# A change to a kernel

A Trainium2 kernel in raw Bass. Each change is traced through the code before it is run; then its result is given, and at the end why.

## The inputs

From the reference program:

~~~python
kernel_name = 'mk_macaron_d2_jaxref_r8_f95d7f'
~~~

The reference program's inputs, by name, type and shape:

~~~text
L0_attn_x: float32 [32, 256, 128]
L0_attn_Wq: float32 [128, 128]
L0_attn_bq: float32 [128]
L0_attn_Wd: float32 [128, 32]
L0_attn_bd: float32 [32]
L0_attn_Wu: float32 [32, 256]
L0_attn_bu: float32 [256]
L0_attn_Wo: float32 [128, 128]
L0_attn_bo: float32 [128]
L0_ffn_weight: float32 [128, 128]
L0_ffn_aux_weight1: float32 [128, 128]
L0_ffn_aux_weight2: float32 [128, 128]
L0_ffn_bias: float32 [128]
L1_attn_Q: float32 [64, 128, 16]
L1_attn_K: float32 [64, 128, 16]
L1_attn_V: float32 [64, 128, 16]
L1_attn_W: float32 [128, 64, 16]
L1_ffn_w_freq_real: float32 [128, 128]
L1_ffn_w_freq_imag: float32 [128, 128]
L1_ffn_bias: float32 [128]
~~~

## The kernel

This version passes the check below. Parts that the changes do not touch are left out, as marked.

~~~python
import concourse.bass as bass
import numpy as np
from concourse import mybir
from contextlib import ExitStack
F32 = mybir.dt.float32
F32R = mybir.dt.float32r
BF16 = mybir.dt.bfloat16
ALU = mybir.AluOpType
ACT = mybir.ActivationFunctionType
AX = mybir.AxisListType
B, T, D = 32, 256, 128
P = 128
TILES = B * T // P
BT = T // P
G = 16
GT = TILES // G
GB = B // G
GW = GT * D
H0, R = 16, 32
E0 = D // H0
H, DQ, DV = 16, 64, 64
PAIRS = H // 2
EPS = 1e-5
Z_EPS = 1e-6
MASKED = -3.0e38
SCORE_SCALE = 1.0 / D
OUT_SCALE = 1.0 / H
LEAD = 5
class Count:
    def __init__(self, i, step=1, base=0):
        self.i, self.step, self.base = i, step, base
    def __add__(self, n):
        return Count(self.i, self.step, self.base + n)
    __radd__ = __add__
    def __sub__(self, n):
        return self + -n
    def __mul__(self, n):
        return Count(self.i, self.step * n, self.base * n)
    __rmul__ = __mul__
def count(n):
    return n.i * n.step + n.base if isinstance(n, Count) else n
def phases(eng, plan, early={}):
    def turn(stages, t):
        for lead, f in stages:
            if 0 <= t + lead < G:
                f(t + lead, (t + lead) % 2)
    last = (G - LEAD) // 2
    before = []
    for stages in plan:
        for t in range(-LEAD, 2):
            if t < 0:
                turn(before, G + t)
            if t in early and not before:
                early[t]()
            turn(stages, t)
        with eng.Fori(1, last) as i:
            for j in range(2):
                for lead, f in stages:
                    f(Count(i, 2, j + lead), (j + lead) % 2)
        for t in range(2 * last, G - LEAD):
            turn(stages, t)
        before = stages
    for t in range(G - LEAD, G):
        turn(before, t)
def batches(eng, batch):
    batch(0, 0, first=True)
    batch(1, 1)
    with eng.Fori(1, B // 2 - 1) as i:
        for j in range(2):
            batch(Count(i, 2, j), j)
    batch(B - 2, 0)
    batch(B - 1, 1, last=True)
def has_batch(b):
    return isinstance(b, Count) or b < B
def above_0(n):
    return isinstance(n, Count) or n > 0
def build(nc, x, Wq, bq, Wd, bd, Wu, bu, Wo, bo, W1, W2, W3, ffn_bias, Q, K, V, W, w_re, w_im, fft_bias, dft, out):
    ctx = ExitStack()
    with ctx:
        def sb(name, shape, dt=F32):
            return ctx.enter_context(nc.sbuf_tensor(name, shape, dt))
        def sem(name):
            return ctx.enter_context(nc.semaphore(name))
        x_all = sb("x_all", [P, TILES * D])
        ident = sb("ident", [P, P])
# ... lines 86 to 93 left out
        BQ, FFN_B, FFT_B, BO_B, KV_B = 0, D, 2 * D, 3 * D, 4 * D
        space = sb("space", [P, 2 * BT * H * DV + 2 * PAIRS * T])
# ... lines 96 to 125 left out
        x_hi = sb("x_hi", [P, 2, T], F32R); x_lo = sb("x_lo", [P, 2, T], F32R)
        qk_hi = sb("qk_hi", [P, 2, 2, T], F32R); qk_lo = sb("qk_lo", [P, 2, 2, T], F32R)
        neg_max = sb("neg_max", [P, 2, 4]); rsum = sb("rsum", [P, 2, 4]); rinv = sb("rinv", [P, 2, 4])
        pr = sb("pr", [P, 2, 2, 3, P])
        pT = sb("pT", [P, 2, 2, 3, P])
        vv = space[:, 0:2 * BT * H * DV].rearrange("p (r t n) -> p r t n", r=2, t=BT)
        yT = space[:, 2 * BT * H * DV:].rearrange("p (r a t) -> p r a t", r=2, a=PAIRS)
        ps = ctx.enter_context(nc.psum_tensor("ps", [P, 8, 512], F32))
        in_x = [sem(f"in_x{k}") for k in range(3)]; in_ffn = sem("in_ffn")
        in_small = sem("in_small"); in_bias = sem("in_bias"); in_qk = sem("in_qk"); in_vw = sem("in_vw")
# ... lines 136 to 150 left out
        pv_done = sem("pv_done"); y_ready = sem("y_ready")
# ... lines 152 to 157 left out
        FFN_LOADS, SMALL_LOADS, BIAS_LOADS = 3, 8, 5
        X_LOADS = (0, 2, 5, G)
        def xg(g, t=0, n=GT):
            return x_all[:, bass.ds(count(g * GW + t * D), n * D)]
        def xb(b, t=0, n=BT):
            return x_all[:, bass.ds(count(b * (BT * D) + t * D), n * D)]
        LIN_Q, LIN_KV, LIN_C, LIN_N, LIN_O = 1, 2, 4, 5, 7
        kv = ps[:, LIN_KV:LIN_KV + 2, :].rearrange("p b (t n) -> p (b t) n", n=2 * P)
        num_den = ps[:, LIN_N:LIN_N + 2, :].rearrange("p b (t n) -> p (b t) n", n=2 * P)
        BANK_OUT = 5
        V_BANKS, W_BANKS = (4, 7), (0, 6)
        BANK_QK, BANK_S, BANK_X, BANK_T = 0, 1, 5, 6
        FIRST_V_BANKS = (BANK_X, BANK_T, BANK_T + 1, BANK_X)
        y_bank = ps[:, BANK_T + 1, 512 - T:512]
        FFN1, LIN, FFN2, SPEC1 = range(4)
        SOFT = 4 * G
        ACT_TILES = {FFN1: 2, LIN: 2, FFN2: 2, SPEC1: 2}
        LN_TURN, W_TURN, ADD_TURN, V_TURN, Z_TURN = 1, 1, 4, 4, 5
        W_STEPS = ((0, 6), (6, 12), (12, 16))
        QK_SCALES = (SCORE_SCALE, 1.0)
        @block.sync
        def _(sp):
            def tiles_of(a, b0, b1):
                return a[b0:b1].rearrange("b (t p) d -> p (b t) d", p=P)
            for k, w in enumerate((W1, W2, W3)):
                sp.dma_start(w123_s[:, k, :], w).then_inc(in_ffn, 16)
            for loaded, g0, g1 in zip(in_x, X_LOADS, X_LOADS[1:]):
                if g0 == X_LOADS[2]:
                    for dst, src in ((bd_s[:], bd.unsqueeze(1)), (wd_s[:], Wd), (wu_s[:], Wu), (wq_s[:], Wq), (wo_s[:], Wo),
                                     (wre_s[:], w_re), (wim_s[:], w_im), (dft_s[:].rearrange("p a d -> p (a d)"), dft)):
                        sp.dma_start(dst, src).then_inc(in_small, 16)
                sp.dma_start(x_all[:, g0 * GW:g1 * GW].rearrange("p (t d) -> p t d", d=D), tiles_of(x, g0 * GB, g1 * GB)).then_inc(loaded, 16)
            sp.dma_start(q_raw, Q.rearrange("q d h -> q (d h)")).then_inc(in_qk, 16)
            sp.dma_start(k_raw, K.rearrange("q d h -> q (d h)")).then_inc(in_qk, 16)
            sp.dma_start(v_raw, V.rearrange("q d h -> q (d h)")).then_inc(in_vw, 16)
            sp.dma_start(w_raw, W.rearrange("d v h -> d (v h)")).then_inc(in_vw, 16)
            with sp.Fori(0, G) as i:
                g = Count(i)
                sp.wait_ge(out_ready, count(GB * g + GB))
                sp.dma_start(out[bass.ds(count(g * GB), GB)].rearrange("b (t p) d -> p (b t) d", p=P),
                             xg(g).rearrange("p (t d) -> p t d", d=D)).then_inc(out_done, 16)
            sp.wait_ge(out_done, 16 * G)
        @block.gpsimd
        def _(pool):
# ... lines 202 to 221 left out
            def inv_std(n, j, w):
                pool.wait_ge(mv_ready, count(n + 1))
                if above_0(n - 1):
                    pool.wait_ge(xn_ready, count(n - 1))
                if w == GT and above_0(n - 1):
                    pool.wait_ge(xn_act_ready, count(n - 1))
                if w == GT:
                    nc.gpsimd.tensor_tensor(neg_mean[:, j, :], mv[:, j, :, 0], minus_1[:], ALU.mult).then_inc(neg_mean_ready, 1)
                nc.gpsimd.tensor_tensor(veps[:, j, 0:w], mv[:, j, 0:w, 1], eps_t[:, 0:w], ALU.add).then_inc(pool_step, 1)
                pool.wait_ge(pool_step, count(n + (POOL0 + 1)))
                nc.gpsimd.tensor_tensor(rstd[:, j, 0:w], veps[:, j, 0:w], half_neg[:, 0:w], ALU.pow).then_inc(rstd_ready, 1)
                if w == GT:
                    pool.wait_ge(rstd_ready, count(n + 1))
                    pool.wait_ge(neg_mean_ready, count(n + 1))
                    nc.gpsimd.tensor_tensor(shift[:, j, :], neg_mean[:, j, :], rstd[:, j, :], ALU.mult).then_inc(shift_ready, 1)
            def g_inv_std(phase):
                return lambda g, j: inv_std(g + phase * G, j, GT)
            phases(pool, [[(5, g_inv_std(phase))] for phase in (FFN1, LIN, FFN2, SPEC1)])
            def scale_probs(n, j):
                pool.wait_ge(rinv_ready, count(n + 1))
                r = rinv[:, j, :].rearrange("p (h q) -> p h q", h=2)
                nc.gpsimd.tensor_tensor(pr[:, j, :, 0, :], pr[:, j, :, 0, :],
                                        r[:, :, 0:1].to_broadcast([P, 2, P]), ALU.mult)
                nc.gpsimd.tensor_tensor(pr[:, j, :, 1:3, :].rearrange("p h b k -> p h (b k)"),
                                        pr[:, j, :, 1:3, :].rearrange("p h b k -> p h (b k)"),
                                        r[:, :, 1:2].to_broadcast([P, 2, 2 * P]), ALU.mult).then_inc(pn_ready, 1)
            pool.wait_ge(in_vw, 32)
            nc.gpsimd.tensor_copy(w_heads.rearrange("d (h v) -> d h v", h=H),
                                  w_raw.rearrange("d (v h) -> d h v", h=H)).then_inc(w_heads_ready, 1)
            def z_inv_std(b):
                pool.wait_ge(z_mv_ready, count(b + 1))
                if above_0(b):
                    pool.wait_ge(z_xn_ready, count(b))
                nc.gpsimd.tensor_tensor(z_veps[:], z_mv[:, :, 1], eps_t[:, 0:BT], ALU.add).then_inc(z_veps_ready, 1)
                pool.wait_ge(z_veps_ready, count(b + 1))
                nc.gpsimd.tensor_tensor(z_rstd[:], z_veps[:], half_neg[:, 0:BT], ALU.pow).then_inc(z_rstd_ready, 1)
            inv_std(SOFT, 0, BT)
            inv_std(SOFT + 1, 1, BT)
            def batch(b, jb, first=False, last=False):
                for p in range(PAIRS):
                    scale_probs(b * PAIRS + p, p % 2)
                    if p == LN_TURN and has_batch(b + 2):
                        inv_std(b + (SOFT + 2), jb, BT)
                    if p == Z_TURN and not first:
                        z_inv_std(b - 1)
# ... lines 267 to 269 left out
        def _(dve):
# ... lines 271 to 273 left out
            def rowstep(ins):
                steps[0] += 1
                ins.then_inc(su_row, 1)
                dve.wait_ge(su_row, count(steps[0]))
# ... lines 278 to 321 left out
            def g_stats(phase):
                def f(g, j):
                    if phase == FFN1 and isinstance(g, int) and g in X_LOADS:
                        dve.wait_ge(in_x[X_LOADS.index(g)], 16)
                    stats(g + phase * G, lambda t: xg(g, t, 1), GT, j, 0 if phase == FFN1 else g + ((phase - 1) * G + 1))
                return f
            def g_norm(phase):
                return lambda g, j: normalise(g + phase * G, lambda t: xg(g, t, 1), GT - ACT_TILES[phase], j)
            def add_tanh(k):
                def f(g, j):
                    dve.wait_ge(th_ready, count(g + (k * G + 1)))
                    nc.vector.scalar_tensor_tensor(out=xg(g), in0=th[:, j, :], scalar=0.5, in1=xg(g),
                                                   op0=ALU.mult, op1=ALU.add).then_inc(x_ready, 1)
                return f
            def add_bank(done, base, bank):
                def f(g, j):
                    dve.wait_ge(done, count(g + (base + 1)))
                    nc.vector.tensor_tensor(xg(g), ps[:, bank(j), :], xg(g), ALU.add).then_inc(x_ready, 1)
                return f
# ... lines 341 to 377 left out
            def ln_soft_stats(b, j):
                stats(b + SOFT, lambda t: xb(b, t, 1), BT, j, 4 * G)
            def ln_soft_norm(b, j):
                normalise(b + SOFT, lambda t: xb(b, t, 1), BT, j)
            def x_low(b, j):
                dve.wait_ge(xhi_ready, count(b + 1))
                nc.vector.tensor_tensor(x_lo[:, j, :], ps[:, BANK_X, 0:T], x_hi[:, j, :].bitcast(F32), ALU.subtract).then_inc(xlo_ready, 1)
            def qk_low(n, j):
                dve.wait_ge(qkhi_ready, count(n + 1))
                if above_0(2 * n - 2):
                    dve.wait_ge(s_done, count(2 * n - 2))
                nc.vector.tensor_tensor(qk_lo[:, j].rearrange("p s k -> p (s k)"), ps[:, BANK_QK, :],
                                        qk_hi[:, j].rearrange("p s k -> p (s k)").bitcast(F32), ALU.subtract).then_inc(qklo_ready, 1)
            def mask_scores(n, j):
                if above_0(2 * n - 2):
                    dve.wait_ge(exp_ready, count(2 * n - 2))
                for h in range(2):
                    dve.wait_ge(s_done, count(2 * n + (1 + h)))
                    nc.vector.memset(pause[:, 2 * j + h:2 * j + h + 1], 0.0)
                    for qt in range(2):
                        w = (qt + 1) * P
                        o = ps[:, BANK_S + 2 * j + h, qt * P:qt * P + w]
                        last = nc.vector.tensor_tensor_reduce(o, o, mask[:, T - w:T], -1.0, -MASKED, ALU.add, ALU.min,
                                                              neg_max[:, j, 2 * h + qt:2 * h + qt + 1])
                    last.then_inc(max_ready, 1)
            def inv_sum(n, j):
                dve.wait_ge(exp_ready, count(2 * n + 2))
                if above_0(n - 1):
                    dve.wait_ge(pn_ready, count(n - 1))
                nc.vector.reciprocal(rinv[:, j, :], rsum[:, j, :]).then_inc(rinv_ready, 1)
            def probs_T(n, j):
                dve.wait_ge(pt_done, count(n + 1))
                if above_0(n - 1):
                    dve.wait_ge(pv_done, count(n - 1))
                nc.vector.tensor_copy(pT[:, j].rearrange("p h b q -> p (h b q)")[:, 0:512],
                                      ps[:, BANK_T, :]).then_inc(pTa_ready, 1)
            def add_z(b):
                dve.wait_ge(w_done, count(b + 1))
                nc.vector.tensor_tensor(xb(b), ps[:, BANK_X, 0:BT * D], xb(b), ALU.add).then_inc(x_ready, 1)
            def add_spectral(b, w_after):
                dve.wait_ge(w_done, count(w_after))
                nc.vector.tensor_tensor(xb(b), ps[:, BANK_X, BT * D:], xb(b), ALU.add).then_inc(out_ready, 1)
            def z_stats(b):
                dve.wait_ge(x_ready, count(b + (SOFT + 1)))
                nc.vector.memset(pause[:, 6:7], 0.0)
                for t in range(BT):
                    last = nc.vector.bn_stats(z_bst[:, t, :], xb(b, t, 1))
                last.then_inc(z_stats_done, 1)
                dve.wait_ge(z_stats_done, count(b + 1))
                nc.vector.memset(pause[:, 5:6], 0.0)
                for t in range(BT):
                    last = nc.vector.bn_aggr(z_mv[:, t, :], z_bst[:, t, :])
                last.then_inc(z_mv_ready, 1)
            def z_norm(b):
                dve.wait_ge(z_rstd_ready, count(b + 1))
                if above_0(b):
                    dve.wait_ge(z_tr_done, count(b))
                for t in range(BT):
                    last = nc.vector.tensor_scalar(z_xn[:, t * D:(t + 1) * D], xb(b, t, 1), z_mv[:, t, 0:1],
                                                   z_rstd[:, t:t + 1], ALU.subtract, ALU.mult)
                last.then_inc(z_xn_ready, 1)
# ... lines 439 to 445 left out
            def v_low():
                for i in range(2):
                    dve.wait_ge(su_hi, count(4 + i + 1))
                    nc.vector.tensor_tensor(v_lo[:, 512 * i:512 * i + 512], ps[:, V_BANKS[i], :],
                                            v_hi[:, 512 * i:512 * i + 512].bitcast(F32), ALU.subtract).then_inc(su_lo, 1)
# ... lines 451 to 457 left out
            qk_low(0, 0)
            qk_low(1, 1)
            mask_scores(0, 0)
            qk_low(2, 0)
            mask_scores(1, 1)
            def batch(b, jb, first=False, last=False):
                for p in range(PAIRS):
                    n, j = b * PAIRS + p, p % 2
                    if not (first and p == 0):
                        probs_T(n - 1, 1 - j)
                    inv_sum(n, j)
                    if p == LN_TURN and not last:
                        x_low(b + 1, 1 - jb)
                    if p == LN_TURN and has_batch(b + 2):
                        ln_soft_stats(b + 2, jb)
                    if p == LN_TURN + 2 and has_batch(b + 2):
                        ln_soft_norm(b + 2, jb)
                    if p == ADD_TURN and not first:
                        add_z(b - 1)
                        if above_0(b - 1):
                            add_spectral(b - 2, b)
                    if p == Z_TURN and not first:
                        z_stats(b - 1)
                    if p == Z_TURN + 1 and not first:
                        z_norm(b - 1)
                    if not (last and p >= PAIRS - 3):
                        qk_low(n + 3, 1 - j)
                    if not (last and p >= PAIRS - 2):
                        mask_scores(n + 2, j)
            batches(dve, batch)
            probs_T(B * PAIRS - 1, 1)
            add_z(B - 1)
            add_spectral(B - 2, B)
            z_stats(B - 1)
            z_norm(B - 1)
            add_spectral(B - 1, B + 1)
        @block.scalar
        def _(act):
            for done, dst, src in ((in_bias, rows[:, FFN_B:FFN_B + D], ffn_bias.unsqueeze(0)), (in_bias, rows[:, BQ:BQ + D], bq.unsqueeze(0)),
                                   (in_bias, rows[:, FFT_B:FFT_B + D], fft_bias.unsqueeze(0)),
                                   (in_bias, rows[:, BO_B:BO_B + D], bo.unsqueeze(0)), (in_bias, rows[:, KV_B:KV_B + 2 * D], bu.unsqueeze(0))):
                act.dma_start(dst, src).then_inc(done, 16)
            act.wait_ge(su_pe, 1)
            nc.scalar.copy(wt_s[:, 0:2, :].rearrange("p a d -> p (a d)"), ps[:, 0, 0:2 * D]).then_inc(su_ev, 1)
            act.wait_ge(su_pe, 2)
            nc.scalar.copy(w23[:], ps[:, 2, 0:D]).then_inc(su_ev, 1)
            act.wait_ge(su_pe, 3)
            nc.scalar.copy(wc[:], ps[:, 3, 0:D]).then_inc(su_ev, 1)
# ... lines 506 to 513 left out
            def qk_weights_high():
                for i in range(4):
                    act.wait_ge(su_pe, count(6 + i))
                    nc.scalar.mul(wqk_hi[:, i // 2, 512 * (i % 2):512 * (i % 2) + 512], ps[:, i, :], QK_SCALES[i // 2]).then_inc(su_hi, 1)
            def v_high():
                for i in range(2):
                    act.wait_ge(su_pe, count(10 + i))
                    nc.scalar.copy(v_hi[:, 512 * i:512 * i + 512], ps[:, V_BANKS[i], :]).then_inc(su_hi, 1)
            def w_out():
                for i in range(2):
                    act.wait_ge(su_pe, count(12 + i))
                    nc.scalar.mul(wz[:, 4 * i:4 * i + 4, :].rearrange("p h d -> p (h d)"), ps[:, W_BANKS[i], :], OUT_SCALE).then_inc(su_ev, 1)
# ... lines 526 to 555 left out
            def exp_k(g, j):
                act.wait_ge(kv_done, count(g + 1))
                if above_0(2 * g - 1):
                    act.wait_ge(phi_ready, count(2 * g - 1))
                nc.scalar.activation(ek[:], kv[:, :, 0:P], ACT.Exp, bias=-1.0).then_inc(ek_ready, 1)
            def values_lin(g, j):
                if above_0(g):
                    act.wait_ge(ctx_done, count(g))
                nc.scalar.copy(vones[:, :, 0:P], kv[:, :, P:2 * P]).then_inc(v0_ready, 1)
# ... lines 565 to 569 left out
            def y0T_out(g, j):
                act.wait_ge(y0t_done, count(g + 1))
                act.wait_ge(mm_done, count(g + G))
                nc.scalar.copy(yT0[:], ps[:, LIN_C, :]).then_inc(yT0_ready, 1)
# ... lines 574 to 578 left out
            def x_high(b, j):
                act.wait_ge(tr_done, count(b + (SOFT + 1)))
                if above_0(2 * PAIRS * (b - 1)):
                    act.wait_ge(s_done, count(2 * PAIRS * (b - 1)))
                nc.scalar.copy(x_hi[:, j, :], ps[:, BANK_X, 0:T]).then_inc(xhi_ready, 1)
            def qk_high(n, j):
                act.wait_ge(qk_done, count(n + 1))
                if above_0(2 * n - 2):
                    act.wait_ge(s_done, count(2 * n - 2))
                nc.scalar.copy(qk_hi[:, j].rearrange("p s k -> p (s k)"), ps[:, BANK_QK, :]).then_inc(qkhi_ready, 1)
            def exp_head(n, j, h):
                act.wait_ge(max_ready, count(2 * n + (1 + h)))
                if h == 0:
                    if above_0(n - 1):
                        act.wait_ge(pt_done, count(n - 1))
                    if above_0(n - 1):
                        act.wait_ge(rinv_ready, count(n - 1))
                for qt in range(2):
                    w = (qt + 1) * P
                    at = 2 * h + qt
                    dst = pr[:, j, h, 0, :] if qt == 0 else pr[:, j, h, 1:3, :].rearrange("p b k -> p (b k)")
                    last = nc.scalar.activation(dst, ps[:, BANK_S + 2 * j + h, qt * P:qt * P + w], ACT.Exp,
                                                bias=neg_max[:, j, at:at + 1], scale=-1.0, accum_out=rsum[:, j, at:at + 1])
                last.then_inc(exp_ready, 1)
            def probs_T(n, j):
                act.wait_ge(pt_done, count(n + 1))
                if above_0(n - 1):
                    act.wait_ge(pv_done, count(n - 1))
                nc.scalar.copy(pT[:, j].rearrange("p h b q -> p (h b q)")[:, 512:768], ps[:, BANK_T + 1, 0:256]).then_inc(pTb_ready, 1)
            def values_out(b, j, c, bank=BANK_X):
                act.wait_ge(v_done, count(4 * b + (c + 1)))
                if c == 0:
                    if above_0(PAIRS * (b - 1)):
                        act.wait_ge(pv_done, count(PAIRS * (b - 1)))
                nc.scalar.copy(vv[:, j, c % 2, 512 * (c // 2):512 * (c // 2) + 512], ps[:, bank, :]).then_inc(v_ready, 1)
            def y_out(b, jb, p):
                act.wait_ge(pv_done, count(b * PAIRS + (p + 1)))
                if p == 0:
                    if above_0(b - 1):
                        act.wait_ge(w_done, count(b - 1))
                nc.scalar.copy(yT[:, jb, p, :], y_bank).then_inc(y_ready, 1)
            def z_xT_out(b):
                act.wait_ge(z_tr_done, count(b + 1))
                if above_0(b):
                    act.wait_ge(w_done, count(b + 1))
                nc.scalar.copy(z_xT[:], ps[:, BANK_X, T:2 * T]).then_inc(z_xT_ready, 1)
            qk_weights_high()
            x_high(0, 0)
# ... lines 627 to 630 left out
                values_out(0, 0, c, FIRST_V_BANKS[c])
            qk_high(1, 1)
            values_out(0, 0, 2, FIRST_V_BANKS[2])
            qk_high(2, 0)
            exp_head(0, 0, 0)
            exp_head(0, 0, 1)
            values_out(0, 0, 3, FIRST_V_BANKS[3])
            def batch(b, jb, first=False, last=False):
                for p in range(PAIRS):
                    n, j = b * PAIRS + p, p % 2
                    if not (first and p == 0):
                        probs_T(n - 1, 1 - j)
                    if not (last and p >= PAIRS - 3):
                        qk_high(n + 3, 1 - j)
                    if not (last and p >= PAIRS - 1):
                        exp_head(n + 1, 1 - j, 0)
                        exp_head(n + 1, 1 - j, 1)
                    if p > 0:
                        y_out(b, jb, p - 1)
                    elif not first:
                        y_out(b - 1, 1 - jb, PAIRS - 1)
                    if p == 0 and above_0(b - 1):
                        z_xT_out(b - 2)
                    if p == 0 and not last:
                        x_high(b + 1, 1 - jb)
                    if p >= V_TURN and not last:
                        values_out(b + 1, 1 - jb, p - V_TURN)
            batches(act, batch)
            probs_T(B * PAIRS - 1, 1)
            y_out(B - 1, 1, PAIRS - 1)
            z_xT_out(B - 2)
            z_xT_out(B - 1)
        @block.tensor
        def _(pe):
            mm, tr = nc.tensor.matmul, nc.tensor.transpose
# ... lines 666 to 668 left out
            tr(ps[:, 0, 0:D], w123_s[:, 0, :], ident[:])
            tr(ps[:, 0, D:2 * D], w123_s[:, 1, :], ident[:]).then_inc(su_pe, 1)
            pe.wait_ge(su_ev, 1)
            mm(ps[:, 2, 0:D], wt_s[:, 1, :], w123_s[:, 2, :], start=True, stop=True).then_inc(su_pe, 1)
# ... lines 673 to 727 left out
            def bias_rows(at, n):
                return bias_bf[:, at:at + n].unsqueeze(1).to_broadcast([P, 512 // n, n])
# ... lines 730 to 807 left out
            def x_transpose(b, j):
                pe.wait_ge(xn_ready, count(b + (SOFT + 1)))
                for t in range(BT):
                    last = tr(ps[:, BANK_X, t * P:(t + 1) * P], xn[:, j, t * D:(t + 1) * D], ident[:])
                last.then_inc(tr_done, 1)
            def qk_product(n, p, jb, j):
                of_pair = slice(p * 2 * DQ, (p + 1) * 2 * DQ)
                for s in range(2):
                    o = ps[:, BANK_QK, s * T:(s + 1) * T]
                    mm(o, wqk_hi[:, s, of_pair], x_hi[:, jb, :], start=True, stop=False, skip_group_check=True)
                    mm(o, wqk_hi[:, s, of_pair], x_lo[:, jb, :], start=False, stop=False, skip_group_check=True)
                    last = mm(o, wqk_lo[:, s, of_pair], x_hi[:, jb, :], start=False, stop=True, skip_group_check=True)
                last.then_inc(qk_done, 1)
            def scores(n, jb, j):
                pe.wait_ge(qklo_ready, count(n + 1))
                if above_0(2 * n - 2):
                    pe.wait_ge(exp_ready, count(2 * n - 2))
                for qt in range(2):
                    w = (qt + 1) * P
                    for k, (q, key) in enumerate(((qk_hi, qk_hi), (qk_hi, qk_lo), (qk_lo, qk_hi))):
                        for h in range(2):
                            of_head = slice(h * DQ, (h + 1) * DQ)
                            last = mm(ps[:, BANK_S + 2 * j + h, qt * P:qt * P + w], q[of_head, j, 0, qt * P:(qt + 1) * P],
                                      key[of_head, j, 1, 0:w], start=(k == 0), stop=(k == 2), skip_group_check=True)
                            if qt == 1 and k == 2:
                                last.then_inc(s_done, 1)
            def probs_transpose(n, j):
                pe.wait_ge(pn_ready, count(n + 1))
                if above_0(n):
                    pe.wait_ge(pTa_ready, count(n))
                for k in range(6):
                    if k == 4 and above_0(n):
                        pe.wait_ge(pTb_ready, count(n))
                        pe.wait_ge(y_ready, count(n))
                    last = tr(ps[:, BANK_T + k // 4, (k % 4) * P:(k % 4 + 1) * P], pr[:, j, k // 3, k % 3, :], ident[:])
                last.then_inc(pt_done, 1)
            def values(b, j, c, bank=BANK_X):
                at = slice(512 * (c // 2), 512 * (c // 2) + 512)
                tok = slice((c % 2) * P, (c % 2 + 1) * P)
                mm(ps[:, bank, :], x_hi[:, j, tok], v_hi[:, at], start=True, stop=False, skip_group_check=True)
                mm(ps[:, bank, :], x_hi[:, j, tok], v_lo[:, at], start=False, stop=False, skip_group_check=True)
                mm(ps[:, bank, :], x_lo[:, j, tok], v_hi[:, at], start=False, stop=True, skip_group_check=True).then_inc(v_done, 1)
            def products(n, p, jb, j):
                pe.wait_ge(pTa_ready, count(n + 1))
                pe.wait_ge(pTb_ready, count(n + 1))
                for kt in range(BT):
                    for k in range(2):
                        h = 2 * p + k
                        last = mm(y_bank[k * DV:(k + 1) * DV, kt * P:T], vv[:, jb, kt, h * DV:(h + 1) * DV],
                                  pT[:, j, k, 0:2, :] if kt == 0 else pT[:, j, k, 2, :], start=(kt == 0), stop=(kt == 1),
                                  skip_group_check=True)
                last.then_inc(pv_done, 1)
            def project_out(b, j, steps):
                pe.wait_ge(y_ready, count(PAIRS * (b + 1)))
                for k in range(*steps):
                    t, p = k // PAIRS, k % PAIRS
                    last = mm(ps[:, BANK_X, t * D:(t + 1) * D], yT[:, j, p, t * P:(t + 1) * P], wz[:, p, :],
                              start=(p == 0), stop=(p == PAIRS - 1), skip_group_check=True)
                if not above_0(b) and steps[1] == BT * PAIRS:
                    last.then_inc(w_done, 1)
            def spectral_transpose(b):
                pe.wait_ge(z_xn_ready, count(b + 1))
                for t in range(BT):
                    last = tr(ps[:, BANK_X, T + t * P:T + (t + 1) * P], z_xn[:, t * D:(t + 1) * D], ident[:])
                last.then_inc(z_tr_done, 1)
            def spectral_product(b):
                o = ps[:, BANK_X, BT * D:]
                mm(o.rearrange("p (t d) -> p t d", d=D), ones_bf[:, 0:P],
                   bias_bf[:, FFT_B:FFT_B + D].unsqueeze(1).to_broadcast([P, BT, D]), start=True, stop=False, skip_group_check=True)
                for t in range(BT):
                    last = mm(o[:, t * D:(t + 1) * D], z_xT[:, t * P:(t + 1) * P], circ[:], start=False, stop=True,
                              skip_group_check=True)
                last.then_inc(w_done, 1)
# ... lines 881 to 892 left out
            values(0, 0, 1, FIRST_V_BANKS[1])
            pe.wait_ge(qklo_ready, 1)
            qk_product(1, 1, 0, 1)
            scores(0, 0, 0)
            values(0, 0, 2, FIRST_V_BANKS[2])
            pe.wait_ge(qklo_ready, 2)
            qk_product(2, 2, 0, 0)
            scores(1, 0, 1)
            pe.wait_ge(v_ready, 1)
            values(0, 0, 3)
            pe.wait_ge(v_ready, 3)
            def batch(b, jb, first=False, last=False):
                for p in range(PAIRS):
                    n, j = b * PAIRS + p, p % 2
                    if not (last and p >= PAIRS - 3):
                        pe.wait_ge(qklo_ready, count(n + 3))
                        qk_product(n + 3, (p + 3) % PAIRS, jb if p + 3 < PAIRS else 1 - jb, 1 - j)
                    if not (last and p >= PAIRS - 2):
                        scores(n + 2, jb if p + 2 < PAIRS else 1 - jb, j)
                    if p > 0:
                        products(n - 1, p - 1, jb, 1 - j)
                    elif not first:
                        products(n - 1, PAIRS - 1, 1 - jb, 1 - j)
                    if p == 0:
                        pe.wait_ge(v_ready, count(4 * (b + 1)))
                        if not last:
                            x_transpose(b + 1, 1 - jb)
                        if above_0(b - 1):
                            spectral_transpose(b - 2)
                    if p == W_TURN and not first:
                        if not last:
                            pe.wait_ge(xlo_ready, count(b + 2))
                        if above_0(b - 1):
                            pe.wait_ge(z_xT_ready, count(b - 1))
                    if W_TURN <= p < W_TURN + len(W_STEPS) and not first:
                        project_out(b - 1, 1 - jb, W_STEPS[p - W_TURN])
                    if p == W_TURN + len(W_STEPS) - 1 and above_0(b - 1):
                        spectral_product(b - 2)
                    if p == V_TURN and not last:
                        pe.wait_ge(xlo_ready, count(b + 2))
                        if not first:
                            pe.wait_ge(x_ready, count(b + SOFT))
                        if above_0(b - 1):
                            pe.wait_ge(out_ready, count(b - 1))
                    if p > V_TURN and not last:
                        pe.wait_ge(v_ready, count(4 * (b + 1) + (p - V_TURN)))
                    if p >= V_TURN and not last:
                        values(b + 1, 1 - jb, p - V_TURN)
                    probs_transpose(n, j)
            batches(pe, batch)
            products(B * PAIRS - 1, PAIRS - 1, 1, 1)
            pe.wait_ge(out_ready, B - 2)
            spectral_transpose(B - 2)
            pe.wait_ge(z_xT_ready, B - 1)
            project_out(B - 1, 1, (0, BT * PAIRS))
            spectral_product(B - 2)
            pe.wait_ge(out_ready, B - 1)
            spectral_transpose(B - 1)
            pe.wait_ge(z_xT_ready, B)
            spectral_product(B - 1)
_INS = ["L0_attn_x", "L0_attn_Wq", "L0_attn_bq", "L0_attn_Wd", "L0_attn_bd", "L0_attn_Wu", "L0_attn_bu",
        "L0_attn_Wo", "L0_attn_bo", "L0_ffn_weight", "L0_ffn_aux_weight1", "L0_ffn_aux_weight2", "L0_ffn_bias",
        "L1_attn_Q", "L1_attn_K", "L1_attn_V", "L1_attn_W", "L1_ffn_w_freq_real", "L1_ffn_w_freq_imag", "L1_ffn_bias"]
def dft_tables():
    a = 2 * np.pi / D * (np.arange(D)[:, None] * np.arange(D)[None, :] % D)
    return np.concatenate([np.cos(a), np.sin(a), -np.sin(a)], axis=1).astype(np.float32)
def kernel(**inputs):
# ... lines 960 to 963 left out
    for name in _INS:
        a = np.ascontiguousarray(inputs[name])
        arrays[name] = a
        args.append(nc.dram_tensor(name, a.shape, mybir.dt.from_np(a.dtype), kind="ExternalInput").ap())
    arrays["dft"] = dft_tables()
    args.append(nc.dram_tensor("dft", (D, 3 * D), F32, kind="ExternalInput").ap())
    args.append(nc.dram_tensor("out", (B, T, D), F32, kind="ExternalOutput").ap())
# ... lines 971 to 974 left out
~~~

## The check

Each version is built for the chip and then run in the instruction-level simulator with its race detector on. The run must end, and the outputs must be finite and agree with the reference within bounds. A version can fail by a data race, a semaphore race, a deadlock, NaN or inf, wrong values, a read of memory that it has not written, or a refusal by the build. The simulator fills memory that was never written with NaN and refuses most reads of bytes that still belong to an earlier tile.

## Change 1, to the kernel above

~~~diff
--- before.py
+++ after.py
@@ -126,10 +126,11 @@
         x_hi = sb("x_hi", [P, 2, T], F32R); x_lo = sb("x_lo", [P, 2, T], F32R)
         qk_hi = sb("qk_hi", [P, 2, 2, T], F32R); qk_lo = sb("qk_lo", [P, 2, 2, T], F32R)
         neg_max = sb("neg_max", [P, 2, 4]); rsum = sb("rsum", [P, 2, 4]); rinv = sb("rinv", [P, 2, 4])
-        pr = sb("pr", [P, 2, 2, 3, P])
+        pr = sb("pr", [P, 3, 2, 3, P])
         pT = sb("pT", [P, 2, 2, 3, P])
         vv = space[:, 0:2 * BT * H * DV].rearrange("p (r t n) -> p r t n", r=2, t=BT)
-        yT = space[:, 2 * BT * H * DV:].rearrange("p (r a t) -> p r a t", r=2, a=PAIRS)
+        y_ring = space[:, 2 * BT * H * DV:]
+        yT = y_ring.rearrange("p (r a t) -> p r a t", r=2, a=PAIRS)
         ps = ctx.enter_context(nc.psum_tensor("ps", [P, 8, 512], F32))
         in_x = [sem(f"in_x{k}") for k in range(3)]; in_ffn = sem("in_ffn")
         in_small = sem("in_small"); in_bias = sem("in_bias"); in_qk = sem("in_qk"); in_vw = sem("in_vw")
@@ -166,13 +167,14 @@
         num_den = ps[:, LIN_N:LIN_N + 2, :].rearrange("p b (t n) -> p (b t) n", n=2 * P)
         BANK_OUT = 5
         V_BANKS, W_BANKS = (4, 7), (0, 6)
-        BANK_QK, BANK_S, BANK_X, BANK_T = 0, 1, 5, 6
-        FIRST_V_BANKS = (BANK_X, BANK_T, BANK_T + 1, BANK_X)
-        y_bank = ps[:, BANK_T + 1, 512 - T:512]
+        BANK_QK, BANK_S, BANK_X, BANK_T, BANK_Y = 0, 1, 5, 6, 7
+        FIRST_V_BANKS = (BANK_X, BANK_T, BANK_Y, BANK_X)
         FFN1, LIN, FFN2, SPEC1 = range(4)
         SOFT = 4 * G
         ACT_TILES = {FFN1: 2, LIN: 2, FFN2: 2, SPEC1: 2}
-        LN_TURN, W_TURN, ADD_TURN, V_TURN, Z_TURN = 1, 1, 4, 4, 5
+        X_TURN, LN_TURN, W_TURN, V_TURN, Z_TURN = 1, 2, 2, 5, 6
+        def pr_of(p):
+            return 0 if p % 2 == 0 else 1 + p % PAIRS // 2 % 2
         W_STEPS = ((0, 6), (6, 12), (12, 16))
         QK_SCALES = (SCORE_SCALE, 1.0)
         @block.sync
@@ -237,13 +239,13 @@
             def g_inv_std(phase):
                 return lambda g, j: inv_std(g + phase * G, j, GT)
             phases(pool, [[(5, g_inv_std(phase))] for phase in (FFN1, LIN, FFN2, SPEC1)])
-            def scale_probs(n, j):
+            def scale_probs(n, j, buf):
                 pool.wait_ge(rinv_ready, count(n + 1))
                 r = rinv[:, j, :].rearrange("p (h q) -> p h q", h=2)
-                nc.gpsimd.tensor_tensor(pr[:, j, :, 0, :], pr[:, j, :, 0, :],
+                nc.gpsimd.tensor_tensor(pr[:, buf, :, 0, :], pr[:, buf, :, 0, :],
                                         r[:, :, 0:1].to_broadcast([P, 2, P]), ALU.mult)
-                nc.gpsimd.tensor_tensor(pr[:, j, :, 1:3, :].rearrange("p h b k -> p h (b k)"),
-                                        pr[:, j, :, 1:3, :].rearrange("p h b k -> p h (b k)"),
+                nc.gpsimd.tensor_tensor(pr[:, buf, :, 1:3, :].rearrange("p h b k -> p h (b k)"),
+                                        pr[:, buf, :, 1:3, :].rearrange("p h b k -> p h (b k)"),
                                         r[:, :, 1:2].to_broadcast([P, 2, 2 * P]), ALU.mult).then_inc(pn_ready, 1)
             pool.wait_ge(in_vw, 32)
             nc.gpsimd.tensor_copy(w_heads.rearrange("d (h v) -> d h v", h=H),
@@ -259,7 +261,7 @@
             inv_std(SOFT + 1, 1, BT)
             def batch(b, jb, first=False, last=False):
                 for p in range(PAIRS):
-                    scale_probs(b * PAIRS + p, p % 2)
+                    scale_probs(b * PAIRS + p, p % 2, pr_of(p))
                     if p == LN_TURN and has_batch(b + 2):
                         inv_std(b + (SOFT + 2), jb, BT)
                     if p == Z_TURN and not first:
@@ -411,8 +413,8 @@
                     dve.wait_ge(pv_done, count(n - 1))
                 nc.vector.tensor_copy(pT[:, j].rearrange("p h b q -> p (h b q)")[:, 0:512],
                                       ps[:, BANK_T, :]).then_inc(pTa_ready, 1)
-            def add_z(b):
-                dve.wait_ge(w_done, count(b + 1))
+            def add_z(b, w_after=None):
+                dve.wait_ge(w_done, count(b + 1 if w_after is None else w_after))
                 nc.vector.tensor_tensor(xb(b), ps[:, BANK_X, 0:BT * D], xb(b), ALU.add).then_inc(x_ready, 1)
             def add_spectral(b, w_after):
                 dve.wait_ge(w_done, count(w_after))
@@ -458,39 +460,43 @@
             qk_low(0, 0)
             qk_low(1, 1)
             mask_scores(0, 0)
-            qk_low(2, 0)
             mask_scores(1, 1)
             def batch(b, jb, first=False, last=False):
                 for p in range(PAIRS):
                     n, j = b * PAIRS + p, p % 2
-                    if not (first and p == 0):
-                        probs_T(n - 1, 1 - j)
-                    inv_sum(n, j)
-                    if p == LN_TURN and not last:
+                    if p % 2 == 0:
+                        inv_sum(n, j)
+                    if p == 0 and above_0(b - 1):
+                        z_norm(b - 2)
+                    if p == X_TURN + 1 and not last:
                         x_low(b + 1, 1 - jb)
                     if p == LN_TURN and has_batch(b + 2):
                         ln_soft_stats(b + 2, jb)
-                    if p == LN_TURN + 2 and has_batch(b + 2):
+                    if p == LN_TURN + 3 and has_batch(b + 2):
                         ln_soft_norm(b + 2, jb)
-                    if p == ADD_TURN and not first:
+                    if p == Z_TURN and not first:
+                        z_stats(b - 1)
+                    if p % 2 == 1:
+                        inv_sum(n, j)
+                    if not (last and p >= PAIRS - 2):
+                        qk_low(n + 2, j)
+                    if p == W_TURN + 2 and not first:
                         add_z(b - 1)
                         if above_0(b - 1):
                             add_spectral(b - 2, b)
-                    if p == Z_TURN and not first:
-                        z_stats(b - 1)
-                    if p == Z_TURN + 1 and not first:
-                        z_norm(b - 1)
-                    if not (last and p >= PAIRS - 3):
-                        qk_low(n + 3, 1 - j)
-                    if not (last and p >= PAIRS - 2):
-                        mask_scores(n + 2, j)
+                    if not (first and p == 0):
+                        probs_T(n - 1, 1 - j)
+                    if p % 2 == 1 and not (last and p == PAIRS - 1):
+                        mask_scores(n + 1, 0)
+                        mask_scores(n + 2, 1)
             batches(dve, batch)
+            z_norm(B - 2)
             probs_T(B * PAIRS - 1, 1)
-            add_z(B - 1)
             add_spectral(B - 2, B)
+            add_z(B - 1, B + 1)
             z_stats(B - 1)
             z_norm(B - 1)
-            add_spectral(B - 1, B + 1)
+            add_spectral(B - 1, B + 2)
         @block.scalar
         def _(act):
             for done, dst, src in ((in_bias, rows[:, FFN_B:FFN_B + D], ffn_bias.unsqueeze(0)), (in_bias, rows[:, BQ:BQ + D], bq.unsqueeze(0)),
@@ -586,17 +592,18 @@
                 if above_0(2 * n - 2):
                     act.wait_ge(s_done, count(2 * n - 2))
                 nc.scalar.copy(qk_hi[:, j].rearrange("p s k -> p (s k)"), ps[:, BANK_QK, :]).then_inc(qkhi_ready, 1)
-            def exp_head(n, j, h):
+            def exp_head(n, j, h, buf):
                 act.wait_ge(max_ready, count(2 * n + (1 + h)))
                 if h == 0:
-                    if above_0(n - 1):
-                        act.wait_ge(pt_done, count(n - 1))
+                    kept = n - 1 if buf == 0 else n - 3
+                    if above_0(kept):
+                        act.wait_ge(pt_done, count(kept))
                     if above_0(n - 1):
                         act.wait_ge(rinv_ready, count(n - 1))
                 for qt in range(2):
                     w = (qt + 1) * P
                     at = 2 * h + qt
-                    dst = pr[:, j, h, 0, :] if qt == 0 else pr[:, j, h, 1:3, :].rearrange("p b k -> p (b k)")
+                    dst = pr[:, buf, h, 0, :] if qt == 0 else pr[:, buf, h, 1:3, :].rearrange("p b k -> p (b k)")
                     last = nc.scalar.activation(dst, ps[:, BANK_S + 2 * j + h, qt * P:qt * P + w], ACT.Exp,
                                                 bias=neg_max[:, j, at:at + 1], scale=-1.0, accum_out=rsum[:, j, at:at + 1])
                 last.then_inc(exp_ready, 1)
@@ -604,23 +611,31 @@
                 act.wait_ge(pt_done, count(n + 1))
                 if above_0(n - 1):
                     act.wait_ge(pv_done, count(n - 1))
-                nc.scalar.copy(pT[:, j].rearrange("p h b q -> p (h b q)")[:, 512:768], ps[:, BANK_T + 1, 0:256]).then_inc(pTb_ready, 1)
+                nc.scalar.copy(pT[:, j].rearrange("p h b q -> p (h b q)")[:, 512:768], ps[:, BANK_Y, j * T:(j + 1) * T]).then_inc(pTb_ready, 1)
             def values_out(b, j, c, bank=BANK_X):
                 act.wait_ge(v_done, count(4 * b + (c + 1)))
                 if c == 0:
                     if above_0(PAIRS * (b - 1)):
                         act.wait_ge(pv_done, count(PAIRS * (b - 1)))
                 nc.scalar.copy(vv[:, j, c % 2, 512 * (c // 2):512 * (c // 2) + 512], ps[:, bank, :]).then_inc(v_ready, 1)
-            def y_out(b, jb, p):
-                act.wait_ge(pv_done, count(b * PAIRS + (p + 1)))
-                if p == 0:
-                    if above_0(b - 1):
-                        act.wait_ge(w_done, count(b - 1))
-                nc.scalar.copy(yT[:, jb, p, :], y_bank).then_inc(y_ready, 1)
-            def z_xT_out(b):
+            def y_out(b, jb, p, first=False):
+                act.wait_ge(pv_done, count(b * PAIRS + p))
+                if p == 1 and above_0(b - 1):
+                    act.wait_ge(w_done, count(b - 1))
+                at = jb * PAIRS + p - 1
+                if at > 0:
+                    nc.scalar.copy(y_ring[:, (at - 1) * T:(at + 1) * T], ps[:, BANK_Y, :]).then_inc(y_ready, 1)
+                else:
+                    if not first:
+                        nc.scalar.copy(yT[:, 1, PAIRS - 1, :], ps[:, BANK_Y, 0:T])
+                    nc.scalar.copy(yT[:, 0, 0, :], ps[:, BANK_Y, T:2 * T]).then_inc(y_ready, 1)
+            def last_y_out():
+                act.wait_ge(pv_done, B * PAIRS)
+                nc.scalar.copy(yT[:, 1, PAIRS - 1, :], ps[:, BANK_Y, 0:T]).then_inc(y_ready, 1)
+            def z_xT_out(b, w_after=None):
                 act.wait_ge(z_tr_done, count(b + 1))
                 if above_0(b):
-                    act.wait_ge(w_done, count(b + 1))
+                    act.wait_ge(w_done, count(b + 1 if w_after is None else w_after))
                 nc.scalar.copy(z_xT[:], ps[:, BANK_X, T:2 * T]).then_inc(z_xT_ready, 1)
             qk_weights_high()
             x_high(0, 0)
@@ -631,35 +646,38 @@
                 values_out(0, 0, c, FIRST_V_BANKS[c])
             qk_high(1, 1)
             values_out(0, 0, 2, FIRST_V_BANKS[2])
-            qk_high(2, 0)
-            exp_head(0, 0, 0)
-            exp_head(0, 0, 1)
+            exp_head(0, 0, 0, 0)
+            exp_head(0, 0, 1, 0)
             values_out(0, 0, 3, FIRST_V_BANKS[3])
             def batch(b, jb, first=False, last=False):
                 for p in range(PAIRS):
                     n, j = b * PAIRS + p, p % 2
-                    if not (first and p == 0):
-                        probs_T(n - 1, 1 - j)
-                    if not (last and p >= PAIRS - 3):
-                        qk_high(n + 3, 1 - j)
-                    if not (last and p >= PAIRS - 1):
-                        exp_head(n + 1, 1 - j, 0)
-                        exp_head(n + 1, 1 - j, 1)
-                    if p > 0:
-                        y_out(b, jb, p - 1)
-                    elif not first:
-                        y_out(b - 1, 1 - jb, PAIRS - 1)
-                    if p == 0 and above_0(b - 1):
+                    if p % 2 == 0:
+                        exp_head(n + 1, 1, 0, pr_of(p + 1))
+                    if not (last and p >= PAIRS - 2):
+                        qk_high(n + 2, j)
+                    if p == X_TURN and above_0(b - 1):
                         z_xT_out(b - 2)
-                    if p == 0 and not last:
+                    if p == X_TURN and not last:
                         x_high(b + 1, 1 - jb)
                     if p >= V_TURN and not last:
                         values_out(b + 1, 1 - jb, p - V_TURN)
+                    if p == 0 and not first:
+                        values_out(b, jb, 3)
+                    if not (first and p == 0):
+                        probs_T(n - 1, 1 - j)
+                    if p % 2 == 0:
+                        exp_head(n + 1, 1, 1, pr_of(p + 1))
+                    else:
+                        if not (last and p == PAIRS - 1):
+                            exp_head(n + 1, 0, 0, 0)
+                            exp_head(n + 1, 0, 1, 0)
+                        y_out(b, jb, p, first)
             batches(act, batch)
+            z_xT_out(B - 2)
             probs_T(B * PAIRS - 1, 1)
-            y_out(B - 1, 1, PAIRS - 1)
-            z_xT_out(B - 2)
-            z_xT_out(B - 1)
+            last_y_out()
+            z_xT_out(B - 1, B + 1)
         @block.tensor
         def _(pe):
             mm, tr = nc.tensor.matmul, nc.tensor.transpose
@@ -831,15 +849,16 @@
                                       key[of_head, j, 1, 0:w], start=(k == 0), stop=(k == 2), skip_group_check=True)
                             if qt == 1 and k == 2:
                                 last.then_inc(s_done, 1)
-            def probs_transpose(n, j):
+            def probs_transpose(n, j, buf, y_calls):
                 pe.wait_ge(pn_ready, count(n + 1))
                 if above_0(n):
                     pe.wait_ge(pTa_ready, count(n))
                 for k in range(6):
                     if k == 4 and above_0(n):
                         pe.wait_ge(pTb_ready, count(n))
-                        pe.wait_ge(y_ready, count(n))
-                    last = tr(ps[:, BANK_T + k // 4, (k % 4) * P:(k % 4 + 1) * P], pr[:, j, k // 3, k % 3, :], ident[:])
+                        pe.wait_ge(y_ready, count(y_calls))
+                    to = ps[:, BANK_T, k * P:(k + 1) * P] if k < 4 else ps[:, BANK_Y, j * T + (k - 4) * P:j * T + (k - 3) * P]
+                    last = tr(to, pr[:, buf, k // 3, k % 3, :], ident[:])
                 last.then_inc(pt_done, 1)
             def values(b, j, c, bank=BANK_X):
                 at = slice(512 * (c // 2), 512 * (c // 2) + 512)
@@ -847,23 +866,23 @@
                 mm(ps[:, bank, :], x_hi[:, j, tok], v_hi[:, at], start=True, stop=False, skip_group_check=True)
                 mm(ps[:, bank, :], x_hi[:, j, tok], v_lo[:, at], start=False, stop=False, skip_group_check=True)
                 mm(ps[:, bank, :], x_lo[:, j, tok], v_hi[:, at], start=False, stop=True, skip_group_check=True).then_inc(v_done, 1)
-            def products(n, p, jb, j):
+            def products(n, p, jb, j, half):
                 pe.wait_ge(pTa_ready, count(n + 1))
                 pe.wait_ge(pTb_ready, count(n + 1))
                 for kt in range(BT):
                     for k in range(2):
                         h = 2 * p + k
-                        last = mm(y_bank[k * DV:(k + 1) * DV, kt * P:T], vv[:, jb, kt, h * DV:(h + 1) * DV],
+                        last = mm(ps[k * DV:(k + 1) * DV, BANK_Y, half * T + kt * P:(half + 1) * T], vv[:, jb, kt, h * DV:(h + 1) * DV],
                                   pT[:, j, k, 0:2, :] if kt == 0 else pT[:, j, k, 2, :], start=(kt == 0), stop=(kt == 1),
                                   skip_group_check=True)
                 last.then_inc(pv_done, 1)
-            def project_out(b, j, steps):
-                pe.wait_ge(y_ready, count(PAIRS * (b + 1)))
+            def project_out(b, j, steps, only=False):
+                pe.wait_ge(y_ready, count(PAIRS // 2 * (b + 1) + 1))
                 for k in range(*steps):
                     t, p = k // PAIRS, k % PAIRS
                     last = mm(ps[:, BANK_X, t * D:(t + 1) * D], yT[:, j, p, t * P:(t + 1) * P], wz[:, p, :],
                               start=(p == 0), stop=(p == PAIRS - 1), skip_group_check=True)
-                if not above_0(b) and steps[1] == BT * PAIRS:
+                if (only or not above_0(b)) and steps[1] == BT * PAIRS:
                     last.then_inc(w_done, 1)
             def spectral_transpose(b):
                 pe.wait_ge(z_xn_ready, count(b + 1))
@@ -895,25 +914,19 @@
             qk_product(1, 1, 0, 1)
             scores(0, 0, 0)
             values(0, 0, 2, FIRST_V_BANKS[2])
-            pe.wait_ge(qklo_ready, 2)
-            qk_product(2, 2, 0, 0)
             scores(1, 0, 1)
             pe.wait_ge(v_ready, 1)
             values(0, 0, 3)
-            pe.wait_ge(v_ready, 3)
             def batch(b, jb, first=False, last=False):
                 for p in range(PAIRS):
                     n, j = b * PAIRS + p, p % 2
-                    if not (last and p >= PAIRS - 3):
-                        pe.wait_ge(qklo_ready, count(n + 3))
-                        qk_product(n + 3, (p + 3) % PAIRS, jb if p + 3 < PAIRS else 1 - jb, 1 - j)
                     if not (last and p >= PAIRS - 2):
-                        scores(n + 2, jb if p + 2 < PAIRS else 1 - jb, j)
-                    if p > 0:
-                        products(n - 1, p - 1, jb, 1 - j)
-                    elif not first:
-                        products(n - 1, PAIRS - 1, 1 - jb, 1 - j)
-                    if p == 0:
+                        pe.wait_ge(qklo_ready, count(n + 2))
+                        qk_product(n + 2, (p + 2) % PAIRS, jb if p + 2 < PAIRS else 1 - jb, j)
+                    if p == 0 and not first:
+                        pe.wait_ge(v_ready, count(4 * b + 3))
+                        values(b, jb, 3)
+                    if p == X_TURN:
                         pe.wait_ge(v_ready, count(4 * (b + 1)))
                         if not last:
                             x_transpose(b + 1, 1 - jb)
@@ -938,15 +951,27 @@
                         pe.wait_ge(v_ready, count(4 * (b + 1) + (p - V_TURN)))
                     if p >= V_TURN and not last:
                         values(b + 1, 1 - jb, p - V_TURN)
-                    probs_transpose(n, j)
+                    if not (first and p == 0):
+                        probs_transpose(n - 1, 1 - j, pr_of(p - 1), b * (PAIRS // 2) + p // 2)
+                    if p % 2 == 1:
+                        if not (last and p == PAIRS - 1):
+                            scores(n + 1, jb if p + 1 < PAIRS else 1 - jb, 0)
+                            scores(n + 2, jb if p + 2 < PAIRS else 1 - jb, 1)
+                        pe.wait_ge(pTb_ready, count(n))
+                        if p > 1:
+                            products(n - 2, p - 2, jb, 1, 0)
+                        elif not first:
+                            products(n - 2, PAIRS - 1, 1 - jb, 1, 0)
+                        products(n - 1, p - 1, jb, 0, 1)
             batches(pe, batch)
-            products(B * PAIRS - 1, PAIRS - 1, 1, 1)
             pe.wait_ge(out_ready, B - 2)
             spectral_transpose(B - 2)
+            probs_transpose(B * PAIRS - 1, 1, pr_of(PAIRS - 1), B * PAIRS // 2)
             pe.wait_ge(z_xT_ready, B - 1)
-            project_out(B - 1, 1, (0, BT * PAIRS))
             spectral_product(B - 2)
+            products(B * PAIRS - 1, PAIRS - 1, 1, 1, 0)
             pe.wait_ge(out_ready, B - 1)
+            project_out(B - 1, 1, (0, BT * PAIRS), only=True)
             spectral_transpose(B - 1)
             pe.wait_ge(z_xT_ready, B)
             spectral_product(B - 1)
~~~

### Trace

1. Hunks in order.
 - `pr` grows from 2 to 3 slots; `y_ring` names the tail of `space`; `yT` is a view of it.
 - `y_bank` goes; `BANK_Y` = 7 is split into halves 0:T and T:2T. `ADD_TURN` goes; X_TURN=1, LN_TURN=2, W_TURN=2, V_TURN=5, Z_TURN=6. `pr_of` gives 0 for even p and 1,2,1,2 for p=1,3,5,7.
 - Pool: `scale_probs` takes `buf`.
 - Vector: `add_z` gains `w_after`; the batch order is rewritten.
 - Scalar: `exp_head` gets `buf` and `kept`; probs_T reads half j of bank 7; `y_out` copies two pairs per call; `z_xT_out` gains `w_after`; the order is new.
 - Tensor: `probs_transpose` is one turn late, `scores` run in pairs on odd turns, `products` two per odd turn, values c=3 moves to the next batch's p=0; the tail is new.

2. Space: `pr` grows by 2·3·128·4 = 3072 bytes per partition. No total can be formed with lines left out, and growth is small.

3. Startup qk chain. PE: qk_product(0) (left out), (1), scores(0), scores(1). Vector: qk_low(0), qk_low(1), mask(0), mask(1). Scalar: qk_high(1), values_out 2, exp(0) both heads, values_out 3. Batch 0, p=0: PE waits `qklo_ready` ≥ 2, which qk_low(1) supplies, then qk_product(2). Scalar p=0: exp_head(1,h0) waits max_ready ≥ 3, from mask_scores(1). Then qk_high(2) waits qk_done 3 and s_done ≥ 2n-2 = 2, from scores(0). Vector p=0: inv_sum(0) waits exp_ready 2; qk_low(2) waits qkhi 3. It closes.

4. First trips on the PE. Does p=1 close? qk_product(3) waits qklo 3. X_TURN: wait v_ready 4. Scalar issued values_out(0,0,3) before the batch, and PE issued values(0,0,3), so it closes. Is bank 5 overwritten there? values 3 uses BANK_X after `v_ready` ≥ 1, and x_transpose follows v_ready 4. Then x_transpose(1) waits xn_ready SOFT+2, from the left-out setup normalise. Then probs_transpose(0, j=0, buf 0, y_calls = 0): pn_ready 1; `above_0(0)` false, so no other wait. It writes banks 6 and 7, half 0. Were the V results in 6 and 7 evacuated? v_ready 4 at p=1 covers them.

5. Continuing p=1: scores(2,·,0) waits qklo ≥ 3 and exp_ready ≥ 2; scores(3,·,1) waits qklo ≥ 4 and exp_ready ≥ 4. Vector p=1: qk_low(3), then probs_T(0), then mask(2), mask(3). qk_low(3) waits qkhi 4 and s_done ≥ 4 (scores 0,1): met. Scalar p=1: qk_high(3), x_high(1), probs_T(0) waits pt_done 1, then exp(2,h0,h1) waits max_ready 5,6, then y_out(p=1) waits pv_done ≥ 1. Vector probs_T(0) waits pt_done 1 only. Vector p=1 inv_sum(1) waits exp_ready 4: Scalar exp(1,h1) issued at the end of p=0. Met.
 PE then waits `pTb_ready` ≥ n = 1 and at p=1, first: skips the former product, runs products(0, 0, jb, 0, 1), which waits pTa 1 and pTb 1 and writes half 1. pv_done = 1. y_out(0,0,1): at = 0, first: copies half 1 to yT[0,0]; y_ready 1.

6. Half conflict: pair j=0 transposes blocks 4,5 into half 0, and its product goes into half 1; pair j=1 transposes into half 1 and its product into half 0. At p=2: probs_transpose(1, 1, pr_of(1)=1, y_calls = 0+1 = 1) waits pTa 1, and at k=4 pTb 1 and y_ready 1, then writes half 1. y_out #1 has read half 1. At p=3: probs_transpose(2, 0, buf 0, y_calls = 1) writes half 0; pTb ≥ 2 shows half 0/1 contents were copied. Then products(1,1,jb,1,0) writes half 0, after `pe.wait_ge(pTb_ready, 3)`: the pTb of pair 2 has evacuated half 0. Then products(2) writes half 1; pTb 2 has evacuated pair 1's half 1. y_out(p=3) waits pv_done ≥ 3, at = 2, and copies y_ring T..3T from [half 0, half 1] = pairs 1, 2. Correct order.

7. Does `start=True` on half 0 harm half 1? The Trainium skill's PSUM page says first_mm clears bits over bank × quadrants, not data. products(1) is complete with kt=0 and kt=1 for both k before products(2) starts; k=0 and k=1 lie in different quadrants. Transposes clear bits too, yet none fall between kt=0 and kt=1. Data stays. This closes.

8. Same-bank collision in 7. At p=3, Scalar's pTb copy of half 0 happens while the PE does what? After probs_transpose(2), the PE runs scores, then the pTb wait, so products do not overlap that copy. Vector reads only bank 6; Scalar y_out reads bank 7 while the PE goes on to p=4: probs_transpose(3) k<4 writes bank 6 after pTa ≥ 3; k=4 waits y_ready 2 (y_calls = 0+2). At p=5: probs_transpose(4) y_calls 2, pTb ≥ 4. Good. At b=1, p=0: probs_transpose(7), y_calls = 4; batch 0 made 4 y_out calls. Good.

9. Deadlock around p=2: Scalar p=2: exp_head(3,h0) waits max_ready 7; kept for buf 2 is n-3 = 0, rinv ≥ 2: inv_sum(1) at Vector p=1. Then qk_high(4), s_done ≥ 6: scores(2) issued at p=1. probs_T(1), exp(3,h1). Vector p=2: inv_sum(2) waits exp_ready 6 and pn 1; Scalar issued exp(2) at p=1 before y_out. x_low, ln stats, qk_low(4), probs_T(1) waits pt_done 2. PE p=2: qk_product(4) waits qklo 4, then probs_transpose(1) waits pn 2, i.e. rinv 2 at Vector p=1. Is Scalar's y_out(1) stuck? It waits pv_done 1, from PE p=1, which needs scores(3), exp_ready ≥ 4: supplied at p=0. Clear.

10. pr reuse. exp(2) into buf 0 waits pt_done ≥ kept = 1 (n=1 call exp_head(2): n-1 = 1): pair 0 transposed. exp(5) into buf pr_of(5)=1 waits pt_done ≥ 2, pair 1. exp(3) in buf 2. At wrap, exp(9): p=1, buf 1; previous user of buf 1 is pair 5; kept = 6, so pairs 0..5. Exact. rsum slot j: exp(n) waits rinv ≥ n-1, pair n-2's sum read. Exact.

11. neg_max and score bank reuse: mask(n) waits exp_ready ≥ 2n-2, exact. scores(n) waits the same. qk slots: qk_high(n) waits s_done ≥ 2n-2, exact. BANK_QK: qk_product(n+2) waits qklo n+2; qk_low follows qk_high. Exact.

12. pT[j]: Vector and Scalar probs_T(n) wait pv_done ≥ n-1, i.e. pairs 0..n-2. At p=2 Scalar probs_T(1) no wait; at p=3 probs_T(2) waits pv 1: given at p=1. At p=4 probs_T(3) waits pv ≥ 2: products(1) at p=3. At p=5 probs_T(4) waits pv 3: products(2) at p=3. No cycle: at p=3 the PE's pTb ≥ 3 needs probs_T(2), which needs pv 1.

13. Bank 5, batch 0→1. p=2 x_high issued at p=1, x_low at Vector p=2. PE V_TURN 5: xlo ≥ 2 wait. values c=0,1,2 at p=5,6,7; values c=3 at next p=0 after v_ready 4b+3 = 7. Scalar: values_out c=3 at p=0, after exp_head and qk_high. PE p=0: qk_product(10) waits qklo 10 (Vector b0 p=7), then v_ready 7 (Scalar b0 p=7). Scalar p=7: values_out(1,·,2), probs_T(6), exp(8), y_out. Good. x_hi slot for batch 1 at c=3: next overwritten by x_high(2) in slot 0, different. x_hi slot 1-jb at x_high(b+1) previously batch b-1; its s_done bound is 16(b-1), meaning only through batch b-2. Readers are qk_product and values of batch b-1, and Vector's x_low(b-1), whose `xlo_ready` the PE waited for before them: x_high follows tr_done(b+1), whose PE issue at X_TURN is after them, and matmuls complete in order. Closes.

14. vv readers: values_out(b+1, c=0) waits pv_done ≥ 8b... with argument b+1: PAIRS·b pairs, all of b-1. At p=5 of batch b, PE products(8b-1) ran at p=1. Reader of vv c=3 (kt=1, heads 8..15) is first pair 4, products at p=5; PE waited v_ready 4(b+1) at p=1. First product of batch at p=1 uses c=0 and c=1. Exact.

15. project_out(b-1) at p=2: waits y_ready 4b+1, supplied by batch b's y_out at p=1 (4b+1 calls). Its at = 0/8 copy includes pair 7 of b-1: jb=1: at = 8, copies y_ring 7T..9T = yT[0,7], yT[1,0]. jb=0: two copies, second increments; Scalar writes in order, but does the first complete? Both issued in order on one strict FIFO queue; the increment fires on the later one's completion. y_out is after PE products at p=1. PE p=2 waits for it; Scalar y_out waits pv_done 8b+1: met. yT reuse: y_out p=1 waits w_done ≥ b-1. Writing yT[jb] destroys batch b-2, whose projection was in batch b-1; spectral_product(b-3) there signals w_done. Count: batch 1 project_out(0) gives 1; batch 2: project_out(1) no inc, spectral_product(0) gives 2; batch b yields b. In batch b, w_done ≥ b-1 is batch b-1's. Exact.

16. Spectral halves. PE p=1: spectral_transpose(b-2) waits z_xn ≥ b-1: Vector z_norm(b-2) at p=0. z_norm waits z_rstd b-1: Pool z_inv_std at p=6 of the previous batch; Vector z_stats p=6 there. z_norm waits z_tr_done ≥ b-2: met in batch b-1. z_stats(b-1) at p=6 follows add_z at p=4. Bank 5: add_z and add_spectral at Vector p=4 wait w_done ≥ b; PE spectral_product at p=4. PE p=5 waits x_ready and out_ready b-1: Vector order at p=4 is add_z after qk_low, before probs_T. PE p=4 issues W_STEP last and spectral before probs_transpose(n-1). No cycle. spectral_product uses z_xT: PE p=2 waits z_xT ≥ b-1; Scalar z_xT_out(b-2) at p=1 waits w_done ≥ b-1. Met.

17. Does z_xT read of bank 5 collide with PE? Scalar p=1 reads T:2T, then x_high reads 0:T; Vector x_low at p=2 reads 0:T after xhi_ready. PE waits xlo and z_xT at p=2. x_transpose and spectral_transpose are successive PE writes to bank 5: tr_done fires after x_transpose, and z_tr_done after the second. Scalar z_xT_out waits z_tr_done first, which follows both. In batch b=1 there is no spectral. For batch `last`, x_transpose is absent. Closed by Scalar's order `z_xT_out(b - 2)` before `x_high(b + 1`.

18. z_mv and z_bst: z_stats(b-1) at p=6 overwrites z_mv read by z_norm(b-2) at p=0 on Vector itself and by Pool z_inv_std(b-2), whose rstd z_norm awaited. Pool z_rstd write waits z_xn_ready ≥ b-1. Fine. LN: stats p=2, Pool inv_std after pair 2's scale, norm at p=5; Pool's scale of pair 2 needs rinv 3 at Vector p=2 start. xn slot jb at norm(b+2): normalise's waits are left out; x_transpose(b) read it a batch earlier.

19. Pool order at p=6: scale_probs(6) then z_inv_std(b-1) waits z_mv, at Vector p=6 after inv_sum. Vector odd inv_sum(7) is after; Vector needs rinv wait pn ≥ 6. Good.

20. Last batch, b=31. Scalar p=6: exp_head(255) and p=7 no exp. Vector p=5: mask(254), mask(255); PE p=5 scores(254), (255): qk_product(254) at p=4, (255) at p=5; qk_low at p=4,5. Good. After: y_calls in batch 31 total 128. PE tail: out_ready 30 (add_spectral(29) at p=4), spectral_transpose(30) waits z_xn 31: Vector z_norm(30). probs_transpose(255) waits pn 256, pTa 255, y_ready 128. Vector z_norm(30) waits z_tr_done 30, met; then probs_T(255). Scalar z_xT_out(30) waits z_tr 31, w_done 31: batch 31 gave 31. probs_T(255), last_y_out waits pv 256.
 PE: z_xT 31, spectral_product(30): w_done 32. products(255, half 0). Then out_ready 31: Vector add_spectral(30, 32). project_out(31, only) waits y_ready 129: last_y_out. w_done 33. Vector add_z(31, 32): `w_after` = B+1 = 33? `add_z(B - 1, B + 1)` is 33. Correct. Spectral_transpose(31) waits z_xn 32, after add_z read bank 5. z_xT_out(31, 33), spectral_product: 34 = B+2. z_xT write over spectral_product(30)'s read: 33 covers it. Output order 30 then 31 is correct.

21. Tail bank 7: products(255) writes half 0; its pair transposed into half 1 and pTb evacuated; half 0 last read by y_out #128 (y_ready 128). Scalar reads after pv 256. Closed.

22. Unordered pieces: x_ready at p=5 waits b+SOFT: add_z count b in SOFT base; the final add_z order still gives 32. Output via out_ready is the same order.

23. Scalar's two copies in y_out at at=0 and `pe.wait_ge(pTb_ready, n)` at every odd turn: Count-aware. `b * (PAIRS // 2) + p // 2` works with Count. `pr_of(p-1)` at p=0 gives pr_of(-1): -1 % 2 = 1; `1 + p % PAIRS // 2 % 2`: 7//2 = 3, 3%2 = 1, giving 2, equal to pr_of(7). `jb * PAIRS + p - 1` is an integer.

24. Weighing: no fault is found. The riskiest access is the shared bank 7, where Scalar copies and PE writes halves in turn; `pe.wait_ge(pTb_ready, count(n))` and `pe.wait_ge(y_ready, count(y_calls))` close it. Residual risk lies in left-out setup and normalise lines. The forecast is a pass.

Verdict before the run: it passes the check (chance of passing: 77 in 100).

### Result

The version passed the check. It also gave the right result on a Trainium2 chip.

## Why change 1 passed

A near version failed with a data race:

~~~text
PsumBankConflict: PSUM bank conflict (core 0): PE WRITE(ps) and the earlier Activation READ(ps) both use PSUM bank 7, partitions 0-31, and nothing orders them: the earlier instruction is Activation instruction #405 and engine PE is only synchronized with Activation instructions through #404.
Prior Instruction I-4218 : ACT TensorCopy wait:S[pv_done]>=1 out=[dt.float32@pT_set+512:[[1536, 128], [1, 256]]] in=[dt.float32@ps_set+3584:[[4096, 128], [1, 256]]]  update:S[pTb_ready]++1
[cut]
~~~

From that version to this one:

~~~diff
--- before.py
+++ after.py
@@ -958,4 +958,5 @@
                             scores(n + 1, jb if p + 1 < PAIRS else 1 - jb, 0)
                             scores(n + 2, jb if p + 2 < PAIRS else 1 - jb, 1)
+                        pe.wait_ge(pTb_ready, count(n))
                         if p > 1:
                             products(n - 2, p - 2, jb, 1, 0)
~~~

The easiest break is bank 7 on odd turns. At p=3 of batch 0 the PE transposes pair 2's last two blocks into half 0. `products(n - 2, p - 2, jb, 1, 0)`, that is products(1), then writes half 0 over them. Inside, it waits only for `pTa_ready` and `pTb_ready` of 2, which say nothing of Scalar's copy of pair 2. The added `pe.wait_ge(pTb_ready, count(n))`, with n = 3, makes the PE wait for that copy.

The near version lacks this one line. Its message names an Activation TensorCopy waiting `pv_done`>=1, from `ps_set+3584` (7·512, bank 7 half 0) into `pT_set+512`: that is `probs_T(2)`. The PE write is not named; from the lines it is likely products(1). PE synchronisation through #404 is likely `qk_high(5)`, reached through scores(5)'s `qklo_ready` wait; #405 is the next copy.

The rule is in the message and in the Trainium skill's PSUM page: two engines on one bank and quadrant need an order. Here the bytes overlap too, so pair 2's probabilities could be lost. Later, `pe.wait_ge(y_ready, count(y_calls))` keeps the transposes off halves that `y_out` still reads.

The trace in hindsight. The forecast was right. Steps 6 and 8 decided it: step 6 names `pTb_ready` 3 before products(1), which is the line the near version lacks, and step 8 rules out the copy overlapping the products.

Step 13 is false: "its s_done bound is 16(b-1), meaning only through batch b-2". The call is x_high(b+1), so `2 * PAIRS * (b - 1)` evaluates to 16b, which covers scores through batch b-1. Its conclusion still holds.

Step 18 in part and step 24's residual doubt rest on left-out lines, `normalise` among them. The pass and the correct chip result settle the step 24 doubt for this run.

To carry over. When one PSUM bank's halves swap between transposes and products, check that each product is ordered after every earlier copy by another engine out of that bank and the quadrants it writes, the other half's included, not only after the copies of its operands.
